# Ordering the gpsimd expert-index loads after DVE routing in a routed FFN kernel with split fp16 weights

A Trainium2 kernel in raw Bass, reviewed for correctness before it was run.

## The reference

~~~python
import numpy as np
import jax
import jax.numpy as jnp
def _softmax(x, axis=-1):
    return jax.nn.softmax(x, axis=axis)
def _gelu(x):
    return jax.nn.gelu(x, approximate=True)
def _silu(x):
    return jax.nn.silu(x)
def _sigmoid(x):
    return jax.nn.sigmoid(x)
def _layernorm(x, axis=-1, eps=1e-05):
    m = jnp.mean(x, axis=axis, keepdims=True)
    v = jnp.var(x, axis=axis, keepdims=True)
    return (x - m) / jnp.sqrt(v + eps)
def _scatter_add(tgt, idx, src, axis=0):
    return tgt.at[idx].add(src)
def _segment_sum(src, seg, n):
    return jax.ops.segment_sum(src, seg, n)
kernel_name = 'mk_adaln_ffn_d1_seqx_r4_291817'
def setup_inputs(seed: int=0):
    np.random.seed(seed)
    _w = jnp.asarray
    def _rec_inputs():
        import jax
        import jax.numpy as jnp
        _rk = jax.random.key(seed)
        x = 7.22e-05 + 1 * jax.random.normal(jax.random.fold_in(_rk, 1), (2, 1024, 256), jnp.float32)
        _lenS = 1024 - jax.random.randint(jax.random.fold_in(_rk, 7), (2,), 0, max(1, 1024 // 4) + 1, jnp.int32)
        _lenS2 = 1024 - jax.random.randint(jax.random.fold_in(_rk, 8), (2,), 0, max(1, 1024 // 4) + 1, jnp.int32)
        cond_8 = jax.random.uniform(jax.random.fold_in(_rk, 11), (2, 8), jnp.float32, 0.0, 0.999837)
        return (x, cond_8)
    x, cond_8 = _rec_inputs()
    def _L0_cond_setup():
        import jax, jax.numpy as jnp
        import numpy as np
        key = jax.random.key(seed)
        k1, k2, k3, k4, k5 = jax.random.split(key, 5)
        B, N, T, O, G = (32, 64, 256, 256, 8)
        x = jax.random.normal(k1, (B, N, T), dtype=jnp.float32)
        y = jax.random.uniform(k2, (B, G), dtype=jnp.float32)
        weight = jax.random.normal(k3, (G, O, T), dtype=jnp.float32) * (1.0 / np.sqrt(T))
        mask = jax.random.uniform(k4, (O, T), dtype=jnp.float32)
        bias = jax.random.normal(k5, (O,), dtype=jnp.float32)
        return {'x': x, 'y': y, 'weight': weight, 'mask': mask, 'bias': bias}
    _L0_cond_all = _L0_cond_setup()
    _L0_cond_in = {k: v for k, v in _L0_cond_all.items() if k in ('weight', 'mask', 'bias')}
    del _L0_cond_all
    def _L0_ffn_setup():
        import jax, jax.numpy as jnp
        import numpy as np
        B, S, D, H, E = (4, 512, 256, 1024, 8)
        key = jax.random.key(seed)
        ks = jax.random.split(key, 8)
        s_d = 1.0 / np.sqrt(D)
        s_h = 1.0 / np.sqrt(H)
        return {'x': jax.random.normal(ks[0], (B, S, D), dtype=jnp.float32), 'gate_w': jax.random.uniform(ks[1], (E, D), jnp.float32, -s_d, s_d), 'gate_b': jax.random.uniform(ks[2], (E,), jnp.float32, -s_d, s_d), 'w1': jax.random.uniform(ks[3], (E, H, D), jnp.float32, -s_d, s_d), 'b1': jax.random.uniform(ks[4], (E, H), jnp.float32, -s_d, s_d), 'w2': jax.random.uniform(ks[5], (E, D, H), jnp.float32, -s_h, s_h), 'b2': jax.random.uniform(ks[6], (E, D), jnp.float32, -s_h, s_h)}
    _L0_ffn_all = _L0_ffn_setup()
    _L0_ffn_in = {k: v for k, v in _L0_ffn_all.items() if k in ('gate_w', 'gate_b', 'w1', 'b1', 'w2', 'b2')}
    del _L0_ffn_all
    return {'x': x, 'cond_8': cond_8, 'L0_cond_weight': _L0_cond_in['weight'], 'L0_cond_mask': _L0_cond_in['mask'], 'L0_cond_bias': _L0_cond_in['bias'], 'L0_ffn_gate_w': _L0_ffn_in['gate_w'], 'L0_ffn_gate_b': _L0_ffn_in['gate_b'], 'L0_ffn_w1': _L0_ffn_in['w1'], 'L0_ffn_b1': _L0_ffn_in['b1'], 'L0_ffn_w2': _L0_ffn_in['w2'], 'L0_ffn_b2': _L0_ffn_in['b2']}
def reference(x, cond_8, L0_cond_weight, L0_cond_mask, L0_cond_bias, L0_ffn_gate_w, L0_ffn_gate_b, L0_ffn_w1, L0_ffn_b1, L0_ffn_w2, L0_ffn_b2):
    import jax
    import jax.numpy as jnp
    def _L0_cond_ref(x, y, weight, mask, bias):
        import jax, jax.numpy as jnp
        import numpy as np
        masked_w = weight * mask[None, :, :]
        w_bot = jnp.einsum('bg,got->bot', y, masked_w)
        return jnp.einsum('bnt,bot->bno', x, w_bot) + bias
    def _L0_ffn_ref(x, gate_w, gate_b, w1, b1, w2, b2):
        import jax, jax.numpy as jnp
        import numpy as np
        B, S, D, H, E = (4, 512, 256, 1024, 8)
        b, s, d = x.shape
        xf = x.reshape(-1, d)
        logits = xf @ gate_w.T + gate_b
        top1 = jnp.argmax(logits, axis=-1)
        out = jnp.zeros_like(xf)
        n_experts = w1.shape[0]
        for e in range(n_experts):
            h = jax.nn.relu(xf @ w1[e].T + b1[e])
            y = h @ w2[e].T + b2[e]
            out = out + jnp.where((top1 == e)[:, None], y, jnp.zeros((), y.dtype))
        return out.reshape(b, s, d)
    x = x + _L0_ffn_ref(_L0_cond_ref(x, cond_8, L0_cond_weight, L0_cond_mask, L0_cond_bias), L0_ffn_gate_w, L0_ffn_gate_b, L0_ffn_w1, L0_ffn_b1, L0_ffn_w2, L0_ffn_b2)
    return x
_drawn_inputs = setup_inputs
def setup_inputs(seed=0):
    import zlib
    import numpy as np
    out = dict(_drawn_inputs(seed))
    spreads = {}
    factors = {'L0_ffn_b1': 4.216, 'L0_ffn_b2': 3.278}
    for name, (base, spread) in spreads.items():
        noise = np.random.default_rng([zlib.crc32(name.encode()), seed]).standard_normal(out[name].shape)
        drawn = base * np.exp(spread * noise) if base else spread * noise
        out[name] = jnp.asarray(drawn.astype(out[name].dtype))
    for name, factor in factors.items():
        out[name] = (out[name] * factor).astype(out[name].dtype)
    return out
~~~

## The kernel before

This version failed with a data race:

~~~text
RaceCondition: Single-core race (core 0)
READ(tile_expert) without proper synchronization with prior op WRITE(tile_expert) which is DVE instruction #85, but this READ is only synchronized with DVE instructions through #84.
Prior Instruction I-1921 : DVE TensorCopy out=[dt.int32@tile_expert_set:[[24, 128], [1, 24]]] in=[dt.float32@tile_e_set+24:[[72, 128], [1, 24]]] 
Current Instruction I-275 :  PL TensorLoad wait:S[ld_b2]>=16 out=[R[Pool_tmp_load_tile_expert_274]] in=[dt.int32@tile_expert_set:[[24, 1], [1, 1]]] 
~~~

~~~python
from contextlib import ExitStack
import concourse.bass as bass
from concourse import mybir
ALU = mybir.AluOpType
ACT = mybir.ActivationFunctionType
AX = mybir.AxisListType
F32 = mybir.dt.float32
F16 = mybir.dt.float16
BF16 = mybir.dt.bfloat16
I32 = mybir.dt.int32
P = 128
B, S, D = 2, 1024, 256
E, H, G = 8, 1024, 8
TOK = B * S
TT = TOK // P
TPB = S // P
KD = D // P
KH = H // P
SLOT_TILES = TOK // P + E - 1
ST = SLOT_TILES + 1
RW = D + E
CW = KD * D
CH = 1024
CPL = D * H // P // CH
CPE = 2 * CPL
CHUNKS = E * CPE
AHEAD = 2
POOL_FROM, POOL_TO = CPE, 2 * CPE
EARLY = 3 * CPE
PER_TILE = 2
WSCALE = 64.0
RING = 4
HALF = KH * P // 2
LOOPS = (SLOT_TILES - 3) // RING
assert SLOT_TILES == 3 + RING * LOOPS
def build(nc, x_t, x_rows, cond_y, cond_w, cond_mask, cond_bias, gate_t, gate_b, w_all, b1_t, b2, out):
    xf_rows = nc.dram_tensor("xf_rows", [TOK, D], F32, kind="Internal").ap()
    with ExitStack() as ctx:
        def sb(name, shape, dt=F32):
            return ctx.enter_context(nc.sbuf_tensor(name, shape, dt))
        def sem(name):
            return ctx.enter_context(nc.semaphore(name))
        wsp = sb("wsp", [P, (CHUNKS + AHEAD) * 2 * CH], F16)
        def place32(n):
            return wsp[:, bass.ds(n * 2 * CH, 2 * CH)].bitcast(F32)
        def hi_of(n):
            return wsp[:, bass.ds(n * 2 * CH, CH)]
        def lo_of(n):
            return wsp[:, bass.ds(n * 2 * CH + CH, CH)]
        at = (CHUNKS + AHEAD - 2 * CPE) * 2 * CH
        condw = wsp[:, at:at + CPE * 2 * CH].bitcast(F32).rearrange("p (g n) -> p g n", g=G)
        at += CPE * 2 * CH
        xT = wsp[:, at:at + CPE * 2 * CH].bitcast(F32).rearrange("p (k n) -> p k n", k=KD)
        stage = sb("stage", [P, TT * RW + 2 * CW + 2 * KD * RW + CW])
        xfl = stage[:, 0:TT * RW].rearrange("p (t n) -> p t n", n=RW)
        at = TT * RW
        wbot = stage[:, at:at + 2 * CW].rearrange("p (b k n) -> p b k n", b=B, k=KD)
        oh_slot = stage[:, at:at + TT * P // 2].bitcast(BF16).rearrange("p (t n) -> p t n", t=TT)
        at += 2 * CW
        rhs = stage[:, at:at + 2 * KD * RW].rearrange("p (b k n) -> p b k n", b=B, k=KD)
        at += 2 * KD * RW
        mask = stage[:, at:at + CW]
        w1s = stage[:, 0:2 * CPL * CH].bitcast(F16).rearrange("p (b n) -> p b n", b=2)
        w2s = stage[:, 2 * CPL * CH:3 * CPL * CH].bitcast(F16).rearrange("p (b n) -> p b n", b=2)
        hT = sb("hT", [P, 2, 2, KH * P], F16)
        products = hT[:, :, :, :].rearrange("p b a n -> p (b a n)").bitcast(F32).rearrange("p (r n) -> p r n", n=CW)
        b2_all = sb("b2_all", [P, E, D])
        y_all = sb("y_all", [P, B * G])
        gate = sb("gate", [P, KD, E])
        bias_col = sb("bias_col", [P, KD])
        bias_mat = sb("bias_mat", [P, KD, P])
        row_bias = sb("row_bias", [P, RW])
        gate_bias = sb("gate_bias", [P, E])
        b1_raw = sb("b1_raw", [P, E, KH])
        b1_s = sb("b1_s", [P, E, KH])
        ident = sb("ident", [P, P])
        ones = sb("ones", [P, P])
        before = sb("before", [P, P], BF16)
        ones_h = sb("ones_h", [P, P], BF16)
        iota_r = sb("iota_r", [P, P], BF16)
        e_less_8 = sb("e_less_8", [P, E])
        tile_no = sb("tile_no", [P, ST])
        tile_at = sb("tile_at", [P, ST])
        usual_goal = sb("usual_goal", [P, ST])
        tok_tile = sb("tok_tile", [P, TT])
        part_no = sb("part_no", [P, 1])
        best = sb("best", [P, TT])
        pick = sb("pick", [P, TT, E])
        first = sb("first", [P, TT])
        oh = sb("oh", [P, E, TT], BF16)
        count = sb("count", [P, E])
        per_tile = sb("per_tile", [P, E * TT])
        upto = sb("upto", [P, E, TT])
        padded_i = sb("padded_i", [P, 2, E], I32)
        padded = sb("padded", [P, E])
        ends = sb("ends", [P, E])
        offs = sb("offs", [P, 3, E])
        place = sb("place", [P, E, TT])
        slot_f = sb("slot_f", [P, TT])
        slot_i = sb("slot_i", [P, 3, TT], I32)
        slot_lo = sb("slot_lo", [P, TT])
        slot_hi = sb("slot_hi", [P, TT])
        sel = sb("sel", [P, TT, ST])
        tok_rhs = sb("tok_rhs", [P, TT, 2 * ST], BF16)
        tok_f = sb("tok_f", [P, 2 * ST])
        tok_sum = sb("tok_sum", [P, ST])
        tok_of_slot = sb("tok_of_slot", [P, ST], I32)
        past = sb("past", [P, ST, E])
        tile_e = sb("tile_e", [P, 3, ST])
        tile_expert = sb("tile_expert", [P, ST], I32)
        split_goal = sb("split_goal", [P, ST], I32)
        xg = sb("xg", [P, RING, D])
        res = sb("res", [P, RING, D])
        xs = sb("xs", [P, 2, 2, D], F16)
        psum = ctx.enter_context(nc.psum_tensor("psum", [P, 8, 512], F32))
        ps_prefix, ps_xT = psum[:, 0, 0:E * TT], psum[:, 0, 0:D]
        ps_wT = [psum[:, 1, :], psum[:, 2, :]]
        ps_gate = [psum[:, 3, 0:(KD + 1) * E], psum[:, 0, 0:KD * E]]
        ps_count, ps_tok = psum[:, 1, 0:E * TT], psum[:, 2, 0:2 * ST]
        ps_rows = [psum[:, 4 + n, 0:RW] for n in range(4)]
        ps_h = [[psum[:, 1 + 2 * n + q, :] for q in range(2)] for n in range(2)]
        ps_y = [psum[:, 5 + n, 0:D] for n in range(2)]
        ld_y, ld_mask, ld_small, ld_b1, ld_b2 = map(sem, ["ld_y", "ld_mask", "ld_small", "ld_b1", "ld_b2"])
        ld_cw = [sem(f"ld_cw{n}") for n in range(4)]
        ld_x = [sem(f"ld_x{n}") for n in range(B)]
        ld_chunk = [sem(f"ld_chunk{n}") for n in range(CPE)]
        landed = sem("landed")
        consts = sem("consts")
        pool_step = sem("pool_step")
        product_ready = sem("product_ready")
        cond_sum = sem("cond_sum")
        wbot0_ready = sem("wbot0_ready")
        wbot1_ready = sem("wbot1_ready")
        wT_ps = sem("wT_ps")
        wT_ready = sem("wT_ready")
        bias_mat_ready = sem("bias_mat_ready")
        b1_ready = sem("b1_ready")
        gate_ps = sem("gate_ps")
        rhs_ready = sem("rhs_ready")
        rows_ps = sem("rows_ps")
        rows_ready = sem("rows_ready")
        rows_stored = sem("rows_stored")
        hi_ready = sem("hi_ready")
        lo_pool = sem("lo_pool")
        lo_dve = sem("lo_dve")
        lo_late = sem("lo_late")
        oh_ready = sem("oh_ready")
        rank_ps = sem("rank_ps")
        dve_step = sem("dve_step")
        tok_rhs_ready = sem("tok_rhs_ready")
        tok_ps = sem("tok_ps")
        experts_known = sem("experts_known")
        routed = sem("routed")
        x_in = [sem(f"x_in{n}") for n in range(RING)]
        res_in = [sem(f"res_in{n}") for n in range(RING)]
        stored = [sem(f"stored{n}") for n in range(RING)]
        res_ready = sem("res_ready")
        xT_ps = sem("xT_ps")
        xhi_ready = sem("xhi_ready")
        xlo_ready = sem("xlo_ready")
        w1_ready = sem("w1_ready")
        w2_ready = sem("w2_ready")
        h_ps = sem("h_ps")
        h_sum = sem("h_sum")
        hhi_ready = sem("hhi_ready")
        hlo_ready = sem("hlo_ready")
        y_ps = sem("y_ps")
        y_ready = sem("y_ready")
        N_CONST = 10
        def late(i, n):
            return not isinstance(i, int) or i >= n
        def split_until(eng, a, split):
            goal = eng.value_load(split_goal[0:1, bass.ds(a, 1)], min_val=0, max_val=CHUNKS - EARLY)
            done = 0
            if late(a, 1):
                done = eng.value_load(split_goal[0:1, bass.ds(a - 1, 1)], min_val=0, max_val=CHUNKS - EARLY)
            more = goal - done
            with eng.If(more > 0):
                with eng.Fori(0, more) as m:
                    split(nc.s_assert_within(done + m, 0, CHUNKS - EARLY - 1, skip_runtime_bounds_check_because=
                                             "done + m < goal, which is at most CHUNKS - EARLY"))
            with eng.Else():
                eng.nop()
        def slot_tiles(eng, tile):
            tile(0, 0, 0, 1)
            tile(1, 1, 1, 1)
            with eng.Fori(0, LOOPS) as j:
                for u in range(RING):
                    tile(RING * j + 2 + u, u % 2, (2 + u) % RING, j + 1 + (2 + u) // RING)
            i = SLOT_TILES - 1
            tile(i, i % 2, i % RING, i // RING + 1)
        block = ctx.enter_context(nc.Block())
        @block.sync
        def _(sp):
            sp.dma_start(y_all[:, :], cond_y.partition_broadcast(P)).then_inc(ld_y, 16)
            for n in range(4):
                sp.dma_start(condw[:, 2 * n:2 * n + 2, :], cond_w[n]).then_inc(ld_cw[n], 16)
                if n == 0:
                    sp.dma_start(mask, cond_mask).then_inc(ld_mask, 16)
            def load_x(b):
                sp.dma_start(xT[:, :, b * S:(b + 1) * S], x_t[:, :, b * S:(b + 1) * S]).then_inc(ld_x[b], 16)
            def load_chunk(e, q):
                src = w_all[bass.ds(e, 1), :, q * CH:(q + 1) * CH].rearrange("o p n -> (o p) n")
                sp.dma_start(place32(e * CPE + q + AHEAD), src).then_inc(ld_chunk[q], 16)
            def confirm(q, turn):
                sp.wait_ge(ld_chunk[q], 16 * turn)
                sp.sem_inc(landed, 1)
            load_x(0)
            for q in range(CPE):
                load_chunk(0, q)
            load_x(1)
            def load_expert(e):
                for q in range(CPE):
                    confirm(q, e)
                    load_chunk(e, q)
            with sp.Fori(1, E - 2) as e:
                load_expert(e)
            sp.wait_ge(wbot0_ready, 1)
            sp.wait_ge(wbot1_ready, 1)
            load_expert(E - 2)
            sp.wait_ge(rows_ps, TT)
            load_expert(E - 1)
            for q in range(CPE):
                confirm(q, E)
        @block.gpsimd
        def _(pool):
            g = nc.gpsimd
            g.memset(ident[:, :], 0.0).then_inc(pool_step, 1)
            g.memset(ones_h[:, :], 1.0).then_inc(pool_step, 1)
            pool.wait_ge(pool_step, 2)
            g.affine_select(out=ident[:, :], in_=ident[:, :], compare_op=ALU.not_equal, fill=1.0, base=0,
                            pattern=[[-1, P]], channel_multiplier=1).then_inc(consts, 1)
            g.memset(ones[:, :], 1.0).then_inc(consts, 1)
            acc = wbot[:, 1, :, :].rearrange("p k n -> p (k n)")
            step = 2
            for n in range(1, G):
                pool.wait_ge(product_ready, n + 1)
                g.tensor_tensor(acc, products[:, 0, :] if n == 1 else acc, products[:, n % 4, :], ALU.add).then_inc(cond_sum, 1)
                pool.wait_ge(cond_sum, n)
            pool.wait_ge(ld_mask, 16)
            g.tensor_tensor(acc, acc, mask, ALU.mult).then_inc(wbot1_ready, 1)
            g.affine_select(out=before[:, :], in_=ones_h[:, :], compare_op=ALU.is_gt, fill=0.0, base=0,
                            pattern=[[1, P]], channel_multiplier=-1).then_inc(consts, 1)
            def iota(t, pattern, base=0, cm=0):
                g.iota(t, pattern, base=base, channel_multiplier=cm,
                       allow_small_or_imprecise_dtypes=True).then_inc(consts, 1)
            iota(iota_r[:, :], [[1, P]])
            iota(e_less_8[:, :], [[1, E]], base=-E)
            iota(tile_no[:, :], [[1, ST]])
            iota(tile_at[:, :], [[P, ST]])
            iota(tok_tile[:, :], [[1, TT]], base=-TT)
            iota(part_no[:, :], [[0, 1]], cm=1)
            iota(usual_goal[:, :], [[PER_TILE, ST]])
            g.memset(xg[:, :, :], 0.0).then_inc(pool_step, 1)
            g.memset(res[:, :, :], 0.0).then_inc(pool_step, 1)
            def store_rows(n):
                pool.wait_ge(rows_ready, 4 * n + 4)
                pool.dma_start(xf_rows[4 * n * P:(4 * n + 4) * P, :].rearrange("(t p) d -> p t d", p=P),
                               xfl[:, 4 * n:4 * n + 4, 0:D]).then_inc(rows_stored, 16)
            for n in range(3):
                store_rows(n)
            for m, n in enumerate(range(POOL_FROM, POOL_TO)):
                pool.wait_ge(hi_ready, n + 1)
                raw = place32(n + AHEAD)
                g.tensor_scalar(raw, raw, WSCALE, 1.0, ALU.mult, ALU.mult).then_inc(cond_sum, 1)
                pool.wait_ge(cond_sum, G + m)
                g.tensor_tensor(lo_of(n), raw, hi_of(n), ALU.subtract).then_inc(lo_pool, 1)
                if m == 0:
                    store_rows(3)
            def token(i):
                return bass.IndirectOffsetOnAxis(ap=tok_of_slot[:, i:i + 1], axis=0)
            def gather_x(i):
                if i >= RING:
                    pool.wait_ge(xT_ps, i - RING + 1)
                g.indirect_dma_start(xg[:, i % RING, :], None, xf_rows, token(i),
                                     bounds_check=TOK - 1, oob_is_err=False).then_inc(x_in[i % RING], 16)
            def gather_res(i):
                if i >= RING:
                    pool.wait_ge(stored[i % RING], 16 * (i // RING))
                g.indirect_dma_start(res[:, i % RING, :], None, x_rows, token(i),
                                     bounds_check=TOK - 1, oob_is_err=False).then_inc(res_in[i % RING], 16)
            def add_b2(i):
                e = pool.value_load(tile_expert[0:1, i:i + 1], min_val=0, max_val=E - 1)
                pool.wait_ge(res_in[i % RING], 16 * (i // RING + 1))
                g.tensor_tensor(res[:, i % RING, :], res[:, i % RING, :],
                                b2_all[:, bass.ds(e, 1), :].rearrange("p a n -> p (a n)"), ALU.add).then_inc(res_ready, 1)
            def scatter(i):
                pool.wait_ge(y_ready, i + 1)
                g.indirect_dma_start(out, token(i), res[:, i % RING, :], None,
                                     bounds_check=TOK - 1, oob_is_err=False).then_inc(stored[i % RING], 16)
            pool.wait_ge(pool_step, 4)
            pool.wait_ge(rows_stored, 64)
            pool.wait_ge(routed, 1)
            gather_x(0)
            gather_x(1)
            gather_res(0)
            gather_x(2)
            gather_res(1)
            gather_x(3)
            pool.wait_ge(ld_b2, 16)
            add_b2(0)
            for i in range(SLOT_TILES):
                if i + RING < SLOT_TILES:
                    gather_x(i + RING)
                if i + 2 < SLOT_TILES:
                    gather_res(i + 2)
                if i + 1 < SLOT_TILES:
                    add_b2(i + 1)
                scatter(i)
            for n in range(RING):
                pool.wait_ge(stored[n], 16 * ((SLOT_TILES - n + RING - 1) // RING))
        @block.scalar
        def _(act):
            a = nc.scalar
            act.dma_start(gate[:, :, :], gate_t).then_inc(ld_small, 16)
            act.dma_start(bias_col[:, :], cond_bias.rearrange("(k p) -> p k", p=P),
                          allow_slow_non_contiguous=True).then_inc(ld_small, 16)
            act.dma_start(row_bias[:, 0:D], cond_bias.partition_broadcast(P)).then_inc(ld_small, 16)
            act.dma_start(gate_bias[:, :], gate_b.partition_broadcast(P)).then_inc(ld_small, 16)
            act.dma_start(b1_raw[:, :, :], b1_t).then_inc(ld_b1, 16)
            act.dma_start(b2_all[:, :, :], b2.partition_broadcast(P)).then_inc(ld_b2, 16)
            act.wait_ge(ld_y, 16)
            for n in range(G):
                if n % 2 == 0:
                    act.wait_ge(ld_cw[n // 2], 16)
                if n >= 4:
                    act.wait_ge(cond_sum, max(n - 4, 1))
                a.mul(products[:, n % 4, :], condw[:, n, :], y_all[:, G + n:G + n + 1]).then_inc(product_ready, 1)
            act.wait_ge(wT_ps, 1)
            a.copy(rhs[:, 0, :, 0:D], ps_wT[0].rearrange("p (k n) -> p k n", k=KD)).then_inc(wT_ready, 1)
            act.wait_ge(ld_b1, 16)
            a.mul(b1_s[:, :, :], b1_raw[:, :, :], WSCALE).then_inc(b1_ready, 1)
            act.wait_ge(wT_ps, 2)
            a.copy(rhs[:, 1, :, 0:D], ps_wT[1].rearrange("p (k n) -> p k n", k=KD)).then_inc(wT_ready, 1)
            def high(n):
                act.wait_ge(landed, n + 1)
                if n >= POOL_TO + AHEAD:
                    act.wait_ge(lo_dve, n - AHEAD + 1 - (POOL_TO - POOL_FROM))
                elif n >= POOL_FROM + AHEAD:
                    act.wait_ge(lo_pool, n - AHEAD + 1 - POOL_FROM)
                elif n >= AHEAD:
                    act.wait_ge(lo_dve, n - AHEAD + 1)
                a.mul(hi_of(n), place32(n + AHEAD), WSCALE).then_inc(hi_ready, 1)
            def high_late(m):
                act.wait_ge(landed, m + EARLY + 1)
                act.wait_ge(lo_late, m + 1)
                a.mul(hi_of(m + EARLY), place32(m + EARLY + AHEAD), WSCALE).then_inc(hi_ready, 1)
            for n in range(EARLY):
                high(n)
            act.wait_ge(lo_pool, POOL_TO - POOL_FROM)
            act.wait_ge(experts_known, 1)
            def w2_copy(i, b):
                e = act.value_load(tile_expert[0:1, bass.ds(i, 1)], min_val=0, max_val=E - 1)
                goal = act.value_load(split_goal[0:1, bass.ds(i, 1)], min_val=0, max_val=CHUNKS - EARLY)
                act.wait_ge(hi_ready, goal + EARLY)
                if late(i, 2):
                    act.wait_ge(y_ps, i - 1)
                src = wsp[:, bass.ds(e * (CPE * 2 * CH) + CPL * 2 * CH, CPL * 2 * CH)].rearrange(
                    "p (c a n) -> p c a n", c=CPL, a=2)[:, :, 0, :]
                a.copy(w2s[:, b, :].rearrange("p (c n) -> p c n", c=CPL), src).then_inc(w2_ready, 1)
            def x_hi(i, b):
                act.wait_ge(xT_ps, i + 1)
                if late(i, 2):
                    act.wait_ge(h_ps, 2 * i - 2)
                a.copy(xs[:, b, 0, :], ps_xT).then_inc(xhi_ready, 1)
            def h_hi(i, b):
                if late(i, 2):
                    act.wait_ge(y_ps, i - 1)
                for q in range(2):
                    act.wait_ge(h_sum, 2 * i + q + 1)
                    a.activation(hT[:, b, 0, q * HALF:(q + 1) * HALF], ps_h[b][q], ACT.Relu).then_inc(hhi_ready, 1)
            split_until(act, 0, high_late)
            x_hi(0, 0)
            def tile(i, b, r, turn):
                if not (isinstance(i, int) and i == SLOT_TILES - 1):
                    split_until(act, i + 1, high_late)
                    x_hi(i + 1, 1 - b)
                h_hi(i, b)
                w2_copy(i, b)
            slot_tiles(act, tile)
        @block.vector
        def _(dve):
            v = nc.vector
            step = [0]
            def then(ins):
                ins.then_inc(dve_step, 1)
                step[0] += 1
                dve.wait_ge(dve_step, step[0])
            dve.wait_ge(ld_y, 16)
            acc = wbot[:, 0, :, :].rearrange("p k n -> p (k n)")
            for n in range(G):
                if n % 2 == 0:
                    dve.wait_ge(ld_cw[n // 2], 16)
                if n == 0:
                    then(v.tensor_scalar(acc, condw[:, 0, :], y_all[:, 0:1], None, ALU.mult))
                else:
                    then(v.scalar_tensor_tensor(acc, condw[:, n, :], y_all[:, n:n + 1], acc, ALU.mult, ALU.add))
            dve.wait_ge(ld_mask, 16)
            v.tensor_tensor(acc, acc, mask, ALU.mult).then_inc(wbot0_ready, 1)
            dve.wait_ge(ld_small, 64)
            dve.wait_ge(consts, 2)
            for k in range(KD):
                last = v.tensor_scalar(bias_mat[:, k, :], ones[:, :], bias_col[:, k:k + 1], None, ALU.mult)
            last.then_inc(bias_mat_ready, 1)
            dve.wait_ge(gate_ps, 1)
            v.tensor_copy(rhs[:, 0, :, D:RW], ps_gate[0][:, 0:KD * E].rearrange("p (k e) -> p k e", k=KD)).then_inc(rhs_ready, 1)
            then(v.tensor_tensor(row_bias[:, D:RW], ps_gate[0][:, KD * E:], gate_bias[:, :], ALU.add))
            def low(n):
                dve.wait_ge(hi_ready, n + 1)
                v.scalar_tensor_tensor(lo_of(n), place32(n + AHEAD), WSCALE, hi_of(n),
                                       ALU.mult, ALU.subtract).then_inc(lo_dve if n < EARLY - AHEAD else lo_late, 1)
            def low_late(m):
                dve.wait_ge(hi_ready, m + EARLY + 1)
                v.scalar_tensor_tensor(lo_of(m + EARLY), place32(m + EARLY + AHEAD), WSCALE, hi_of(m + EARLY),
                                       ALU.mult, ALU.subtract).then_inc(lo_late, 1)
            for t in range(TT):
                if t == TPB - 2:
                    dve.wait_ge(gate_ps, 2)
                    v.tensor_copy(rhs[:, 1, :, D:RW], ps_gate[1].rearrange("p (k e) -> p k e", k=KD)).then_inc(rhs_ready, 1)
                dve.wait_ge(rows_ps, t + 1)
                v.tensor_tensor(xfl[:, t, :], ps_rows[t % 4], row_bias[:, :], ALU.add).then_inc(rows_ready, 1)
                if t in (8, 10, 12, 14):
                    low((t - 8) // 2)
            logits = xfl[:, :, D:RW]
            def over_e(t):
                return t.unsqueeze(2).to_broadcast([P, TT, E])
            e_bc = e_less_8[:, :].unsqueeze(1).to_broadcast([P, TT, E])
            dve.wait_ge(rows_ready, TT)
            dve.wait_ge(consts, N_CONST)
            then(v.tensor_reduce(best[:, :], logits, AX.X, ALU.max))
            then(v.tensor_tensor(pick[:, :, :], logits, over_e(best[:, :]), ALU.is_equal))
            then(v.tensor_tensor(pick[:, :, :], pick[:, :, :], e_bc, ALU.mult))
            then(v.tensor_reduce(first[:, :], pick[:, :, :], AX.X, ALU.min))
            v.tensor_tensor(oh[:, :, :].rearrange("p e t -> p t e"), e_bc, over_e(first[:, :]),
                            ALU.is_equal).then_inc(oh_ready, 1)
            dve.wait_ge(rank_ps, 1)
            then(v.tensor_copy(per_tile[:, :], ps_count))
            v.tensor_reduce(count[:, :], per_tile[:, :].rearrange("p (e t) -> p e t", e=E), AX.X, ALU.add)
            upto_f = upto[:, :, :].rearrange("p e t -> p (e t)")
            then(v.tensor_tensor_scan(upto_f, ones[:, 0:E * TT], per_tile[:, :], 0.0, ALU.mult, ALU.add))
            then(v.tensor_scalar(padded_i[:, 0, :], count[:, :], float(P - 1), None, ALU.add))
            then(v.tensor_scalar(padded_i[:, 1, :], padded_i[:, 0, :], -P, None, ALU.bitwise_and))
            then(v.tensor_copy(padded[:, :], padded_i[:, 1, :]))
            v.tensor_tensor(offs[:, 1, :], upto[:, :, TT - 1], count[:, :], ALU.subtract)
            then(v.tensor_tensor_scan(ends[:, :], ones[:, 0:E], padded[:, :], 0.0, ALU.mult, ALU.add))
            then(v.tensor_tensor(offs[:, 0, :], ends[:, :], padded[:, :], ALU.subtract))
            then(v.tensor_tensor(offs[:, 2, :], offs[:, 0, :], offs[:, 1, :], ALU.subtract))
            place_f = place[:, :, :].rearrange("p e t -> p (e t)")
            then(v.tensor_tensor(place_f, upto_f, per_tile[:, :], ALU.subtract))
            then(v.tensor_tensor(place_f, ps_prefix, place_f, ALU.add))
            then(v.tensor_tensor(place[:, :, :], place[:, :, :], offs[:, 2, :].unsqueeze(2).to_broadcast([P, E, TT]), ALU.add))
            then(v.tensor_tensor(place[:, :, :], place[:, :, :], oh[:, :, :], ALU.mult))
            then(v.tensor_reduce(slot_f[:, :], place[:, :, :].rearrange("p e t -> p t e"), AX.X, ALU.add))
            then(v.tensor_copy(slot_i[:, 0, :], slot_f[:, :]))
            v.tensor_scalar(slot_i[:, 1, :], slot_i[:, 0, :], P - 1, None, ALU.bitwise_and)
            then(v.tensor_scalar(slot_i[:, 2, :], slot_i[:, 0, :], 7, None, ALU.logical_shift_right))
            v.tensor_copy(slot_lo[:, :], slot_i[:, 1, :])
            then(v.tensor_copy(slot_hi[:, :], slot_i[:, 2, :]))
            then(v.tensor_tensor(sel[:, :, :], tile_no[:, :].unsqueeze(1).to_broadcast([P, TT, ST]),
                                 slot_hi[:, :].unsqueeze(2).to_broadcast([P, TT, ST]), ALU.is_equal))
            v.tensor_scalar(tok_rhs[:, :, 0:ST], sel[:, :, :], part_no[:, 0:1], None, ALU.mult)
            v.tensor_tensor(tok_rhs[:, :, ST:2 * ST], sel[:, :, :],
                            tok_tile[:, :].unsqueeze(2).to_broadcast([P, TT, ST]), ALU.mult).then_inc(tok_rhs_ready, 1)
            for t in range(TT):
                v.tensor_scalar(oh_slot[:, t, :], iota_r[:, :], slot_lo[:, t:t + 1], None, ALU.is_equal).then_inc(tok_rhs_ready, 1)
            then(v.tensor_tensor(past[:, :, :], ends[:, :].unsqueeze(1).to_broadcast([P, ST, E]),
                                 tile_at[:, :].unsqueeze(2).to_broadcast([P, ST, E]), ALU.is_le))
            then(v.tensor_reduce(tile_e[:, 0, :], past[:, :, :], AX.X, ALU.add))
            then(v.tensor_scalar(tile_e[:, 1, :], tile_e[:, 0, :], float(E - 1), None, ALU.min))
            dve.wait_ge(tok_ps, 1)
            then(v.tensor_copy(tok_f[:, :], ps_tok))
            then(v.scalar_tensor_tensor(tok_sum[:, :], tok_f[:, ST:2 * ST], float(P), tok_f[:, 0:ST], ALU.mult, ALU.add))
            v.tensor_scalar(tok_of_slot[:, :], tok_sum[:, :], float(TOK), None, ALU.add).then_inc(routed, 1)
            v.tensor_copy(tile_expert[:, :], tile_e[:, 1, :])
            then(v.tensor_scalar(tile_e[:, 2, :], tile_e[:, 1, :], float(CPE), float(CPE - EARLY), ALU.mult, ALU.add))
            then(v.tensor_tensor(tile_e[:, 0, :], tile_e[:, 2, :], usual_goal[:, :], ALU.max))
            v.tensor_scalar(split_goal[:, :], tile_e[:, 0, :], float(CHUNKS - EARLY), None, ALU.min).then_inc(experts_known, 1)
            for n in range(POOL_TO, EARLY):
                low(n)
            dve.wait_ge(lo_pool, POOL_TO - POOL_FROM)
            dve.wait_ge(experts_known, 1)
            dve.wait_ge(routed, 1)
            dve.wait_ge(b1_ready, 1)
            dve.wait_ge(rows_stored, 64)
            dve.wait_ge(tok_ps, 1)
            def expert(i):
                return dve.value_load(tile_expert[0:1, bass.ds(i, 1)], min_val=0, max_val=E - 1)
            def w1_copy(i, b):
                e = expert(i)
                goal = dve.value_load(split_goal[0:1, bass.ds(i, 1)], min_val=0, max_val=CHUNKS - EARLY)
                dve.wait_ge(lo_late, goal + AHEAD)
                if late(i, 2):
                    dve.wait_ge(h_ps, 2 * i - 2)
                v.tensor_copy(w1s[:, b, :], wsp[:, bass.ds(e * (CPE * 2 * CH), CPL * 2 * CH)]).then_inc(w1_ready, 1)
            def x_lo(i, b):
                dve.wait_ge(xhi_ready, i + 1)
                v.tensor_tensor(xs[:, b, 1, :], ps_xT, xs[:, b, 0, :], ALU.subtract).then_inc(xlo_ready, 1)
            def add_b1(i, b):
                e = expert(i)
                for q in range(2):
                    dve.wait_ge(h_ps, 2 * i + q + 1)
                    bias = b1_s[:, bass.ds(e, 1), q * 4:q * 4 + 4].rearrange("p o k -> p (o k)").unsqueeze(2).to_broadcast([P, 4, P])
                    h = ps_h[b][q].rearrange("p (k n) -> p k n", k=4)
                    v.tensor_tensor(h, h, bias, ALU.add).then_inc(h_sum, 1)
            def h_lo(i, b):
                for q in range(2):
                    dve.wait_ge(hhi_ready, 2 * i + q + 1)
                    v.scalar_tensor_tensor(hT[:, b, 1, q * HALF:(q + 1) * HALF], ps_h[b][q], 0.0,
                                           hT[:, b, 0, q * HALF:(q + 1) * HALF], ALU.max, ALU.subtract).then_inc(hlo_ready, 1)
            def y_out(i, b, r):
                dve.wait_ge(y_ps, i + 1)
                dve.wait_ge(res_ready, i + 1)
                v.scalar_tensor_tensor(res[:, r, :], ps_y[b], 1.0 / (WSCALE * WSCALE), res[:, r, :],
                                       ALU.mult, ALU.add).then_inc(y_ready, 1)
            split_until(dve, 0, low_late)
            w1_copy(0, 0)
            x_lo(0, 0)
            def tile(i, b, r, turn):
                last = isinstance(i, int) and i == SLOT_TILES - 1
                if not last:
                    split_until(dve, i + 1, low_late)
                    w1_copy(i + 1, 1 - b)
                add_b1(i, b)
                if not last:
                    x_lo(i + 1, 1 - b)
                h_lo(i, b)
                if late(i, 1):
                    y_out(i - 1, 1 - b, (r - 1) % RING)
            slot_tiles(dve, tile)
            i = SLOT_TILES - 1
            y_out(i, i % 2, i % RING)
        @block.tensor
        def _(pe):
            t_ = nc.tensor
            def turn_w(b):
                pe.wait_ge([wbot0_ready, wbot1_ready][b], 1)
                for kt in range(KD):
                    for ko in range(KD):
                        last = t_.transpose(ps_wT[b][:, kt * D + ko * P:kt * D + ko * P + P],
                                            wbot[:, b, ko, kt * P:kt * P + P], ident[:, :])
                last.then_inc(wT_ps, 1)
            def fold_gate(b):
                for kt in range(KD):
                    for ko in range(KD):
                        last = t_.matmul(ps_gate[b][:, kt * E:(kt + 1) * E], wbot[:, b, ko, kt * P:kt * P + P],
                                         gate[:, ko, :], start=(ko == 0), stop=(ko == KD - 1))
                if b == 0:
                    for ko in range(KD):
                        last = t_.matmul(ps_gate[0][:, KD * E:], bias_mat[:, ko, :], gate[:, ko, :],
                                         start=(ko == 0), stop=(ko == KD - 1))
                last.then_inc(gate_ps, 1)
            pe.wait_ge(consts, 2)
            turn_w(0)
            pe.wait_ge(ld_small, 64)
            pe.wait_ge(bias_mat_ready, 1)
            fold_gate(0)
            for t in range(TT):
                b = t // TPB
                if t == TPB - 2:
                    turn_w(1)
                    fold_gate(1)
                if t % TPB == 0:
                    pe.wait_ge(ld_x[b], 16)
                    pe.wait_ge(wT_ready, b + 1)
                    pe.wait_ge(rhs_ready, b + 1)
                if t >= 4:
                    pe.wait_ge(rows_ready, t - 3)
                for k in range(KD):
                    last = t_.matmul(ps_rows[t % 4], xT[:, k, t * P:(t + 1) * P], rhs[:, b, k, :],
                                     start=(k == 0), stop=(k == KD - 1))
                last.then_inc(rows_ps, 1)
            pe.wait_ge(oh_ready, 1)
            pe.wait_ge(consts, N_CONST)
            oh_f = oh[:, :, :].rearrange("p e t -> p (e t)")
            t_.matmul(ps_prefix, before[:, :], oh_f, start=True, stop=True)
            t_.matmul(ps_count, ones_h[:, :], oh_f, start=True, stop=True).then_inc(rank_ps, 1)
            for t in range(TT):
                pe.wait_ge(tok_rhs_ready, t + 2)
                last = t_.matmul(ps_tok, oh_slot[:, t, :], tok_rhs[:, t, :], start=(t == 0), stop=(t == TT - 1))
            last.then_inc(tok_ps, 1)
            pe.wait_ge(routed, 1)
            pe.wait_ge(experts_known, 1)
            def turn_x(i, b, r, turn):
                pe.wait_ge(x_in[r], 16 * turn)
                if late(i, 1):
                    pe.wait_ge(xlo_ready, i)
                for k in range(KD):
                    last = t_.transpose(ps_xT[:, k * P:(k + 1) * P], xg[:, r, k * P:(k + 1) * P], ident[:, :])
                last.then_inc(xT_ps, 1)
            def layer1(i, b):
                pe.wait_ge(w1_ready, i + 1)
                pe.wait_ge(xlo_ready, i + 1)
                if late(i, 2):
                    pe.wait_ge(hlo_ready, 2 * i - 2)
                for c in range(KH):
                    o = ps_h[b][c // 4][:, (c % 4) * P:(c % 4 + 1) * P]
                    for k in range(KD):
                        for wp, xp in ((0, 0), (0, 1), (1, 0)):
                            w = k * 2 * CH + wp * CH + c * P
                            last = t_.matmul(o, w1s[:, b, w:w + P], xs[:, b, xp, k * P:(k + 1) * P],
                                             start=(k + wp + xp == 0), stop=(k == KD - 1 and wp == 1))
                    if c % 4 == 3:
                        last.then_inc(h_ps, 1)
            def layer2(i, b):
                e = pe.value_load(tile_expert[0:1, bass.ds(i, 1)], min_val=0, max_val=E - 1)
                pe.wait_ge(w2_ready, i + 1)
                pe.wait_ge(hlo_ready, 2 * i + 2)
                if late(i, 2):
                    pe.wait_ge(y_ready, i - 1)
                for c in range(KH):
                    chunk = CPL + c * D // CH
                    low = wsp[:, bass.ds(e * (CPE * 2 * CH) + chunk * 2 * CH + CH + c * D % CH, D)]
                    high = w2s[:, b, c * D:(c + 1) * D]
                    for hp, w in ((0, high), (1, high), (0, low)):
                        last = t_.matmul(ps_y[b], hT[:, b, hp, c * P:(c + 1) * P], w,
                                         start=(c == 0 and w is high and hp == 0), stop=(c == KH - 1 and w is low))
                last.then_inc(y_ps, 1)
            turn_x(0, 0, 0, 1)
            def tile(i, b, r, turn):
                layer1(i, b)
                if not (isinstance(i, int) and i == SLOT_TILES - 1):
                    turn_x(i + 1, 1 - b, (r + 1) % RING, turn + (1 if r == RING - 1 else 0))
                if late(i, 1):
                    layer2(i - 1, 1 - b)
            slot_tiles(pe, tile)
            layer2(SLOT_TILES - 1, (SLOT_TILES - 1) % 2)
def kernel(x, cond_8, L0_cond_weight, L0_cond_mask, L0_cond_bias, L0_ffn_gate_w, L0_ffn_gate_b,
           L0_ffn_w1, L0_ffn_b1, L0_ffn_w2, L0_ffn_b2):
    import numpy as np
    import concourse.bacc as bacc
    from concourse.bass_utils import run_bass_kernel_spmd
    def c(a):
        return np.ascontiguousarray(a)
    x, y, cw, cm, cb, gw, gb, w1, b1, w2, b2 = map(np.asarray, (
        x, cond_8, L0_cond_weight, L0_cond_mask, L0_cond_bias, L0_ffn_gate_w, L0_ffn_gate_b,
        L0_ffn_w1, L0_ffn_b1, L0_ffn_w2, L0_ffn_b2))
    rows = x.reshape(TOK, D)
    w1_l = w1.transpose(0, 2, 1).reshape(E, KD, P, H).transpose(0, 2, 1, 3).reshape(E, P, D * H // P)
    w2_l = w2.transpose(0, 2, 1).reshape(E, KH, P, D).transpose(0, 2, 1, 3).reshape(E, P, D * H // P)
    arrays = {
        "x_t": c(rows.T.reshape(KD, P, TOK).transpose(1, 0, 2)),
        "x_rows": c(rows),
        "cond_y": c(y.reshape(B * G)),
        "cond_w": c(cw.reshape(4, 2, KD, P, D).transpose(0, 3, 1, 2, 4).reshape(4, P, 2, CW)),
        "cond_mask": c(cm.reshape(KD, P, D).transpose(1, 0, 2).reshape(P, CW)),
        "cond_bias": c(cb),
        "gate_t": c(gw.T.reshape(KD, P, E).transpose(1, 0, 2)),
        "gate_b": c(gb),
        "w_all": c(np.concatenate([w1_l, w2_l], axis=2)),
        "b1_t": c(b1.reshape(E, KH, P).transpose(2, 0, 1)),
        "b2": c(b2),
    }
    nc = bacc.Bacc("TRN2", target_bir_lowering=False, num_devices=1)
    args = [nc.dram_tensor(n, a.shape, mybir.dt.from_np(a.dtype), kind="ExternalInput").ap() for n, a in arrays.items()]
    out = nc.dram_tensor("out", (TOK, D), F32, kind="ExternalOutput").ap()
    build(nc, *args, out)
    r = run_bass_kernel_spmd(nc, [arrays], core_ids=[0])
    return r.results[0]["out"].reshape(B, S, D)
~~~

## The change

The kernel folds the conditional linear layer and the gate into one fp32 matmul, routes each token to its top expert, and runs 23 padded slot tiles through a two-layer FFN using high/low fp16 weight pairs. Routing is published in two steps, `routed` for the token indices and `experts_known` for the expert indices and split goals, so that gathers can begin before the expert table is ready. The change makes the gpsimd queue wait for `experts_known` before its first load of `tile_expert`, after the first gathers have been issued. This orders the bias lookup in `add_b2` behind the DVE write.

~~~diff
--- before.py
+++ after.py
@@ -297,8 +297,9 @@
             gather_x(2)
             gather_res(1)
             gather_x(3)
             pool.wait_ge(ld_b2, 16)
+            pool.wait_ge(experts_known, 1)
             add_b2(0)
             for i in range(SLOT_TILES):
                 if i + RING < SLOT_TILES:
                     gather_x(i + RING)
~~~

## The check

The check is the build for the chip, then a run in the instruction-level simulator with its race detector on. The run must end, and the outputs must be finite and agree with the reference within bounds. The ways it can end:

A. it passes
B. a data race: two accesses to the same memory (SBUF, PSUM or DRAM) that nothing orders, a PSUM bank conflict among them
C. a semaphore race: a wait that different increments can meet, or an increment or clear that is not ordered with a wait and can change what the wait sees
D. deadlock or hang: instructions wait on each other for ever, whether the build finds the cycle, the simulator stops, or the run times out
E. NaN or inf turns up in an output or on the way
F. wrong values: finite, but they differ from the reference by more than the check allows
G. a read of memory that was never written or still holds another tile's data, or an access out of bounds
H. the build refuses the kernel: no space, an operand or instruction that the hardware rules do not allow, or a check of the builder such as low-precision accumulation
I. the chip stops the program with an error

## The review, before the run

**The changed place.** `tile_expert` is written by DVE #85, `v.tensor_copy(tile_expert[:, :], tile_e[:, 1, :])`, which has no increment of its own. `routed` comes from the instruction before it, which matches the report "through #84". `experts_known` is incremented by the `split_goal` write, three DVE instructions after #85. The report counts synchronisation by position in the DVE stream, so waiting for that increment covers #85.

The wait stands before `add_b2(0)`, so it covers all 23 `value_load`s on this queue. ACT, PE and DVE already wait for it. Nothing rewrites `tile_expert` or `split_goal` later.

**Deadlock from the new wait.** Reaching `experts_known` needs `tok_ps`, earlier routing and the first four weight splits on DVE, nothing that Pool gives later. Pool's contributions (`consts`, `cond_sum`, `wbot1_ready`, `lo_pool`, row stores) precede the wait in its program. There is no cycle.

**Main loop, SBUF**
- `xg`: `gather_x(i)` waits `xT_ps >= i-3`, and `turn_x` waits `x_in[r] >= 16*turn`. In the loop `turn = j+1+(2+u)//4`, which equals `i//4+1`. Safe.
- `res`: the chain is gather, `res_in`, `add_b2`, `res_ready`, `y_out`, `y_ready`, scatter, `stored`, gather. The final waits of 6, 6, 6 and 5 turns match 23 tiles.
- `xs` and `w1s`: reuse waits for `h_ps >= 2i-2`, which is `layer1(i-2)` finished.
- `hT` and `w2s`: reuse waits for `y_ps >= i-1`, which is `layer2(i-2)` finished.
- `w2s` overlays the tail of `xfl`, and ACT never waits for `rows_stored`. `w2_copy(0)` follows `h_hi(0)`, which waits for DVE's `h_sum`, and DVE waited `rows_stored` 64. Safe transitively.
- `layer2` reads low weights straight from `wsp`. `hlo_ready` follows `split_until(i)` on DVE, and DVE also waited `lo_pool` 4. Safe.

**Split counts.** `lo_dve` ends at 6 (chunks 0–3, 8, 9), and `high(10)` and `high(11)` wait for 5 and 6. `lo_late` starts at 2 from chunks 10 and 11, and `high_late(m)` needs `m+1`, which is chunk `m+10`, the raw data in slot `m+12`. `w1_copy` waits `goal+2`. Goals are monotone and at most 20, so the highest raw slot is 33 of 34. ACT and DVE run the same goals at matching points, so neither starves.

**Chunk loads.** Expert 6 overwrites `condw` after both `wbot` semaphores. Expert 7 overwrites `xT` after `rows_ps` 16.

**PSUM**
- `ps_h` pairs are banks 1/2 and 3/4. `h_ps`, `h_sum`, `hhi_ready` and `hlo_ready` serialise each bank.
- `ps_xT` (bank 0) is rewritten only after `xlo_ready >= i`.
- `ps_y` (banks 5/6) waits `y_ready >= i-1`. At the start of the first dynamic trip this is zero, which is harmless.
- Accumulation groups sharing a bank run one after another, so the clearing rule in the Trainium skill's "PSUM — Partial Sum Buffer" page is respected.

**Semaphores.** Each compute counter has one incrementing engine. Multi-DMA counters (`ld_small`, `rows_stored`) are awaited only at their full totals. Each ring semaphore has one transfer in flight.

**Values.** Padding slots give index 2048, which is skipped. `xg` and `res` were zeroed and `pool_step` 4 awaited, so stale rows stay finite. With weights scaled by 64, fp16 high plus low keeps enough precision. A gate tie flipped by fp32 rounding is unlikely.

**Least trusted place.** Successive scatters into `out` are not ordered with each other. Real token rows are unique, so the writes are disjoint, unless the detector treats the whole tensor as written. The dynamic loops after the old stopping point are the other unproven region, but no missing edge turned up there.

A 0.82, B 0.08, C 0.02, D 0.02, E 0.01, F 0.03, G 0.01, H 0.01, I 0.00

Forecast: A

## The result

The version passed the check.

## Why

**The reported race.** The earlier run names the read. It is a PL `TensorLoad` of `tile_expert_set:[[24, 1], [1, 1]]`, with no column offset, carrying only `wait:S[ld_b2]>=16`. That is the `value_load` in `add_b2(0)`, just below `pool.wait_ge(ld_b2, 16)`.

The write is DVE #85, `v.tensor_copy(tile_expert[:, :], tile_e[:, 1, :])`. The gpsimd queue had waited for `routed`, whose increment sits on the `tok_of_slot` write just before it. This fits "through #84".

The change adds `pool.wait_ge(experts_known, 1)` before that call. `experts_known` is incremented by the `split_goal` write. Counting on from #85, the two `tile_e` writes are #86 and #87, and `split_goal` is #88. A wait on #88 covers #85 in the detector's terms. The two runs differ only by this line, so they decide the point.

One wait serves all 23 tiles, because `tile_expert` is never written again and every later load follows in the same queue.

Slips that would break it (not run):
- placing the wait after `add_b2(0)`, which leaves the first load exposed;
- moving the `tile_expert` copy below the `split_goal` write, which puts the write behind the increment.

**No new deadlock.** In code order gpsimd's `consts`, `lo_pool` and row stores come before the new wait. DVE reaches `experts_known` after `tok_ps`, without `res_ready`, `stored` or anything else that gpsimd gives later.

**Rings.** `gather_x(i)` waits `xT_ps` for `i - RING + 1`, so PE has read the slot. In the loop the turn `j + 1 + (2 + u) // RING` equals `i // 4 + 1`. `gather_res(i)` waits `16 * (i // RING)` on `stored`, which is the scatter of tile `i-4`.

**Shared staging.** In fp32 columns, `xfl` is 0–4224, `oh_slot` 4224–5248, `rhs` 5248–6304, and `w2s` 4096–6144. So `w2s` covers the tail of `xfl`, all of `oh_slot` and most of `rhs`. ACT waits `experts_known`, which lies behind `tok_ps` and all the row matmuls. That frees `oh_slot` and `rhs`. The `xfl` tail is freed through `h_sum`, since DVE waits `rows_stored` 64 first. Without that DVE wait, the first `w1s` copy, `w1_copy(0, 0)`, would not be ordered with the row stores; the later `w1s` copies and every `w2s` copy would still follow `xT_ps`, which lies behind gpsimd's own `rows_stored` wait before its gathers.

**Weight splitting.** Chunk `n` is raw in place `n+2`, so `high_late(m)` overwrites raw chunk `m+10`. Its wait, `lo_late >= m + 1`, matches, because `lo_late` counts chunks 10 and 11 first. Goals stop at 20, so the last raw place is 33 of 0–33. A wait for `m` would let ACT overwrite data that DVE still reads.

**PSUM.** `ps_h` uses banks 1–4, `ps_xT` bank 0, and `ps_y` banks 5 and 6. `h_ps`, `h_sum`, `hhi_ready` and `hlo_ready` pass each `ps_h` bank from engine to engine.

**Padding.** Padding slots have index 2048, above `bounds_check=TOK - 1`. `xg` and `res` are zeroed first, so skipped rows are finite.

**What is not settled.** The earlier output shows one race. It does not say whether others lay behind it, and only the pass shows that none was reported. The routing drawn, the split branches taken, and the margin of the outputs against the bound are not shown.

## On a chip

The pass does not show chip timing: DVE #85 carries no increment and is covered only through #88, and the Trainium skill's "VectorE: DVE Perf Modes" reports stale same-engine reads between consecutive unsynchronised instructions, which one intervening instruction removed there; the page does not measure a read by another engine behind a later instruction's increment. That a chip skips the out-of-range padding rows of the indirect DMAs, as `oob_is_err=False` intends, rests on the code alone.

## The review in hindsight

The review was right. The step that decided it was reading which instruction carries the increment: "`experts_known` is incremented by the `split_goal` write, three DVE instructions after #85", followed by noting that one wait "covers all 23 `value_load`s on this queue" and that nothing rewrites the table.

Its second useful step was to go past the line where the earlier run stopped and count the loops: ring turns, `lo_late` against `high_late`, and the PSUM banks. Those counts hold.

One check was narrower than the code needs. The review says that `w2s` overlays "the tail of `xfl`" and closes only that. By the offsets, `w2s` also covers `oh_slot` and most of `rhs`. ACT's wait on `experts_known`, behind `tok_ps`, closes both, so the conclusion stands.

The place it trusted least, successive scatters into `out`, was left open. The pass shows that the detector reported nothing there for this routing.

## What to carry to other kernels

When a queue reads a table written by another engine, find the instruction that carries the awaited increment and check that it stands at or after the write in the writer's order; here the earlier signal missed it by one instruction. If the write is a DMA, look at its own completion semaphore, because DMA completions need not follow issue order, and do not count an increment on a sequencer-only instruction as completion unless its engine has already waited for that work (or, for compute, drained), as `confirm` does with `ld_chunk` before it raises `landed`. When a result is published in two signals, list each consumer's loads against the signal that covers them. After adding a wait, check that the signal does not depend on work the waiting queue does later, then check the code past the old stopping point, since an earlier failure report may show only one fault.
